# A change to a kernel

A Trainium2 kernel in raw Bass. Each change is traced through the code before it is run; then its result is given, and at the end why.

## The inputs

From the reference program:

~~~python
kernel_name = 'mk_vit_tower_d1_tok_img256_r4_701a72'
~~~

The reference program's inputs, by name, type and shape:

~~~text
x: float32 [2, 1, 1024, 64]
L0_tok_d_gamma_batched: float32 [1024, 1024]
L0_tok_Wq: float32 [64, 64]
L0_tok_bq: float32 [64]
L0_tok_Wk: float32 [64, 64]
L0_tok_bk: float32 [64]
L0_tok_Wv: float32 [64, 64]
L0_tok_bv: float32 [64]
L0_tok_Wo: float32 [64, 64]
L0_tok_bo: float32 [64]
L0_tok_prelu_a: float32 []
L0_attn_E: float32 [64, 256]
L0_attn_Dx: float32 [256, 64]
L0_attn_Dy: float32 [256, 64]
L0_ffn_gate_w: float32 [64, 8]
L0_ffn_gate_b: float32 [8]
L0_ffn_w1: float32 [8, 64, 256]
L0_ffn_b1: float32 [8, 256]
L0_ffn_w2: float32 [8, 256, 64]
L0_ffn_b2: float32 [8, 64]
~~~

## The kernel

This version passes the check below. Parts that the changes do not touch are left out, as marked.

~~~python
import concourse.bass as bass
from concourse import mybir
from contextlib import ExitStack
B, T, D = 2, 1024, 64
N = 256
NE, F = 8, 256
P = 128
NT = T // P
HALF = T // 2
CAP = (5 * B * T) // (4 * NE)
SLOTS = NE * CAP
KS = CAP // 64
PAIRS = NE // 2
DECAY = 0.97
TILE_DECAY = DECAY ** P
WARM = 6
WARM_BLOCKS, WARM_BLOCK = 5, 8
LN_EPS, L1_EPS = 1e-5, 1e-12
BIG = 1e35
PROJ = [("wq", 2 * D), ("wk", 2 * D), ("wv", D), ("bq", 1), ("bk", 1), ("bv", D)]
PARAMS = [("wo", 2 * D), ("bo", D), ("dxt", N), ("dyt", N), ("et", 2 * D), ("a", 1), ("b1", 2 * NE), ("b2", PAIRS * D), ("gate", 2 * NE), ("gb", NE)]
CONSTS = [("ident", P), ("ident97", P), ("upper", P), ("tri", P), ("near", P), ("prev", P),
          ("grow", 1), ("decay", 1), ("first", NT * NE), ("base", NT * NE), ("halves", 2)]
def place(tau):
    return 2 * (tau % 4) + tau // 4
GROUPS = [(0, 0, 8), (1, 0, 4), (1, 4, 2), (1, 6, 2)]
RECURRENCE = ([("wo", 0, 9), ("prelu", 0, 20), ("centre", 0, 20), ("norm", 0, 30), ("norm", 1, 5), ("vt", 0, 16), ("vt", 1, 6)]
              + [("dx", n, 7) for n in range(4)]
              + [("usum", 0, 10), ("usum", 1, 10), ("clamp", 0, 22), ("beta", 0, 32), ("scan", 0, 13), ("at", 0, 26), ("scan", 1, 13),
                 ("at", 1, 24), ("wt", 0, 7), ("wt", 1, 7), ("grow", 0, 17), ("wt", 2, 7), ("wt", 3, 7)]
              + [("chunk", j, 6) for j in range(4)] + [("grow", 1, 13)] + [("chunk", j, 6) for j in range(4, NT)] + [("aT", 0, 20)] + [("dy", n, 9) for n in range(4)]
              + [("q", 0, 45), ("q", 1, 20), ("h2", 0, 22), ("h3", 0, 40), ("gate", 0, 30), ("slots", 0, 130)])
EXPERTS = [sum([[("xt", p, 10), ("up", p, 45), ("down", p, 20)] for p in range(PAIRS)], []) + [("gather", 0, 0)],
# ... lines 34 to 36 left out
MIXING_START = 10
MIXING_FILL = 8
def mixing_units(b):
    return ([("proj", b, i) for i in range(4)] + [("score", b, 0), ("score", b, 1), ("proj", b, 4)]
            + [("score", b, i) for i in range(2, 2 * NT)])
UNITS = {(b, name, i): n + b * (2 * NT + 5) for b in range(B) for n, (name, _, i) in enumerate(mixing_units(b))}
UNIT_LIST = sum([mixing_units(b) for b in range(B)], [])
def program_order():
    mixing = [[("x", b, 0), ("x", b, 1)] + mixing_units(b) + [("retained", b, 0)] for b in range(B)]
    at, timed = 0, []
# ... lines 47 to 49 left out
    end, at = at, MIXING_START
# ... lines 51 to 63 left out
ORDER = program_order()
def columns(table):
    at, out = 0, {}
    for name, width in table:
        out[name] = (at, at + width)
        at += width
    return out, at
ACOL, AWIDTH = columns(PROJ)
PCOL, PWIDTH = columns(PARAMS)
CCOL, CWIDTH = columns(CONSTS)
def build(nc, x2, wa, gammaT, params, consts, w1, w2, out, slots_in, slots_out):
    f32, f32r, bf16, i32 = mybir.dt.float32, mybir.dt.float32r, mybir.dt.bfloat16, mybir.dt.int32
    ALU = mybir.AluOpType
    ACT = mybir.ActivationFunctionType
    AX = mybir.AxisListType.X
    ctx = ExitStack()
    with ctx:
        def sb(name, shape, dt=f32):
            return ctx.enter_context(nc.sbuf_tensor(name, shape, dt))
        def pb(name, shape, dt=f32):
            return ctx.enter_context(nc.psum_tensor(name, shape, dt))
        def sem(name):
            return ctx.enter_context(nc.semaphore(name))
        def ts(j):
            return slice(j * P, (j + 1) * P)
        def hs(i):
            return slice(i * HALF, (i + 1) * HALF)
        def both(name, shape, dt=f32):
            return [sb(f"{name}_{b}", shape, dt) for b in range(B)]
        def small(name):
            return [sb(name, [P, NT, D]), small_room(name).rearrange("p (j d) -> p j d", d=D)]
        def flat(name):
            return [sb(name, [P, HALF]), small_room(name)]
        def small_room(name):
            k = small_used[0]
            small_used[0] += 1
            if k < NG:
                return gs[:, k, :]
            if k < NG + 4:
                return x_sb[(k - NG) // 2][:, hs(k % 2)]
            return sb(name + "_1", [P, HALF])[:, :]
        def in_gamma(name, shape, lo, pattern, **sizes):
            chunks = shape[1] * shape[2] // T
            view = gam[:, lo:lo + chunks, :] if pattern is None else gam[:, lo:lo + chunks, :].rearrange("p a t -> p (a t)").rearrange(pattern, **sizes)
            return [sb(name, shape), view]
        x_sb = both("x_sb", [P, T])
        x_hi = sb("x_hi", [P, T], f32r)
        x_lo = sb("x_lo", [P, T], f32r)
        wa_sb = sb("wa_sb", [P, AWIDTH])
        wa_hilo = sb("wa_hilo", [P, 5 * D], f32r)
        dx_hilo = sb("dx_hilo", [P, N], f32r)
        gam = sb("gam", [P, NT, T])
        par = sb("par", [P, PWIDTH])
        cst = sb("cst", [P, CWIDTH])
        warm = sb("warm", [P, HALF], bf16)
        w1_hilo = sb("w1_hilo", [P, NE, F], f32r)
        w2_sb = sb("w2_sb", [P, NE, 2, D])
        ones = sb("ones", [P, 1])
        ones8 = sb("ones8", [P, NT])
        junk = sb("junk", [P, 1])
        big = sb("big", [P, P])
        tri_bf = sb("tri_bf", [P, P], bf16)
        ones_bf = sb("ones_bf", [P, P], bf16)
        etc = sb("etc", [P, 2, D])
        et_mean = sb("et_mean", [P, 2])
        xbT_hi = sb("xbT_hi", [P, 2, KS, 2, D], f32r)
        xbT_lo = sb("xbT_lo", [P, 2, KS, 2, D], f32r)
        hm_all = sb("hm_all", [P, 8 * CAP])
        hm = hm_all[:, :].rearrange("p (a g c t) -> p a g c t", a=2, g=2, c=2)
        w1_raw = hm_all[:, 0:NE * F].rearrange("p (e f) -> p e f", e=NE)
        q_hi = sb("q_hi", [P, T], f32r)
        q_lo = sb("q_lo", [P, T], f32r)
        k_hilo = sb("k_hilo", [P, T], f32r)
        v_sb = sb("v_sb", [P, NT, D])
        NG = 6
        gs = sb("gs", [P, NG, HALF])
        small_used = [0]
        vh = [sb("vh", [P, T], f32r), q_hi]
        vl = [sb("vl", [P, T], f32r), q_lo]
        ret, aT, aT2, h3T = flat("ret"), flat("aT"), flat("aT2"), flat("h3T")
        y1, h, hc, sq, lb, lbc, pq = (small(n) for n in ("y1", "h", "hc", "sq", "lb", "lbc", "pq"))
        w = in_gamma("w_all", [P, 2, T], 0, None)
        yT = in_gamma("yT", [P, 2, T], 2, None)
        wT = in_gamma("wT", [P, NT, 2 * P], 4, "p (j n) -> p j n", n=2 * P)
        att = in_gamma("att", [P, NT, P], 6, "p (j t) -> p j t", t=P)
        state = in_gamma("state", [P, NT, 2 * D], 7, "p (j t) -> p j t", t=2 * D)
        y2 = [sq[b] for b in range(B)]
        vn = [att[b][:, :, :].rearrange("p j (g d) -> p j g d", g=2) for b in range(B)]
        flat_ = "p a t -> p (a t)"
        xb = [(w[0][:, :, :] if p == 3 else wT[0][:, :, :]).rearrange(flat_)[:, p % 3 * KS * P:(p % 3 + 1) * KS * P]
              .rearrange("p (k g d) -> p k g d", k=KS, g=2) for p in range(PAIRS)]
        yb_sb = yT[0][:, :, :].rearrange(flat_)[:, 0:PAIRS * KS * D].rearrange("p (a k d) -> p a k d", a=PAIRS, k=KS)
        fin = y1
        fpos, frep, fmask = sq[0], lbc[0], lb[0][:, :, :].bitcast(i32)
        h2c = both("h2c", [P, NT, D])
        h3 = both("h3", [P, NT, D])
        lg = both("lg", [P, NT, NE])
        ex = both("ex", [P, NT, NE])
        key = both("key", [P, NT, NE])
        oh = both("oh", [P, NT, NE], bf16)
        slot_i = both("slot_i", [P, NT], i32)
        yg = both("yg", [P, NT, D])
        NC = 40
        col_sb = both("col_sb", [P, NC, NT])
        ring2 = pb("S01", [P, T])
        S2 = pb("S2", [P, HALF])
        S = [ring2[:, 0:HALF], ring2[:, HALF:T], S2[:, :]]
        R = pb("R", [P, HALF])
        M0 = [pb("M0", [P, HALF]), S2]
        M3 = [pb("M3", [P, HALF]), R]
        AB = [pb("AB", [P, T]), ring2]
        ABh = [[AB[b][:, 0:HALF], AB[b][:, HALF:T]] for b in range(B)]
        def pcol(name, lo=0, hi=P):
            a, z = PCOL[name]
            return par[lo:hi, a:z]
        def ccol(name):
            a, z = CCOL[name]
            return cst[:, a:z]
        DXB = [[M0[b][:, :], M3[b][:, :], ABh[b][0], ABh[b][1]] for b in range(B)]
        DYB = [[ABh[b][0], ABh[b][1], M0[b][:, :], ABh[b][0]] for b in range(B)]
        XTB = AB[0][:, 0:KS * P]
        UPB = [[M0[0][:, :], ABh[0][0], ABh[0][1], M0[0][:, :]], [S2[:, :], ring2[:, 0:HALF], ring2[:, HALF:T], M0[0][:, :]]]
        DNB = [[M3[0][:, 0:CAP]], [R[:, 0:CAP], M3[0][:, 0:CAP]]]
        def over(col, n):
            return col.unsqueeze(2).to_broadcast([P, NT, n])
        d_x = [sem(f"d_x{b}") for b in range(B)]
        d_wa, d_par, d_cst, d_w1, d_w2 = (sem(n) for n in ("d_wa", "d_par", "d_cst", "d_w1", "d_w2"))
        d_gam = [sem(f"d_gam{i}") for i in range(NT)]
        d_zero, d_out = sem("d_zero"), sem("d_out")
        d_scatter = [sem(f"d_scatter{b}") for b in range(B)]
        d_xb = [[sem(f"d_xb{b}{p}") for p in range(PAIRS)] for b in range(B)]
        d_yb = [sem(f"d_yb{b}") for b in range(B)]
        d_gather = [sem(f"d_gather{g}") for g in range(len(GROUPS))]
        s_set = sem("s_set")
        s_bfc = sem("s_bfc")
        s_etc = sem("s_etc")
        s_whi, s_wlo = sem("s_whi"), sem("s_wlo")
        s_xhi, s_xlo = sem("s_xhi"), sem("s_xlo")
        s_proj, s_hi, s_lo, s_v = sem("s_proj"), sem("s_hi"), sem("s_lo"), sem("s_v")
        s_score, s_gs, s_gv = sem("s_score"), sem("s_gs"), sem("s_gv")
        s_ret, s_mix, s_y = sem("s_ret"), sem("s_mix"), sem("s_y")
        s_hc, s_hsq = sem("s_hc"), sem("s_hsq")
        s_var = [sem(f"s_var{k}") for k in range(5)]
        s_root = [sem(f"s_root{k}") for k in range(5)]
        s_r = sem("s_r")
        s_vn2 = sem("s_vn2")
        s_vn, s_vt, s_vhi, s_vlo = sem("s_vn"), sem("s_vt"), sem("s_vhi"), sem("s_vlo")
        s_dx, s_u, s_us = sem("s_dx"), sem("s_u"), sem("s_us")
        s_usum, s_cm, s_m, s_beta = sem("s_usum"), sem("s_cm"), sem("s_m"), sem("s_beta")
        s_abc, s_w = sem("s_abc"), sem("s_w")
        s_cl, s_lb = sem("s_cl"), sem("s_lb")
# ... lines 215 to 219 left out
        s_dy, s_yy = sem("s_dy"), sem("s_yy")
        s_q, s_qsq, s_p = sem("s_q"), sem("s_qsq"), sem("s_p")
        s_h2, s_h2sq, s_h3 = sem("s_h2"), sem("s_h2sq"), sem("s_h3")
        s_h3t, s_h3tev = sem("s_h3t"), sem("s_h3tev")
        s_lg, s_lgev, s_dl, s_ex = sem("s_lg"), sem("s_lgev"), sem("s_dl"), sem("s_ex")
        s_oh, s_cum, s_cumev, s_slot = sem("s_oh"), sem("s_cum"), sem("s_cumev"), sem("s_slot")
        s_xt, s_xthi, s_xtlo = sem("s_xt"), sem("s_xthi"), sem("s_xtlo")
        s_up, s_hma, s_hmd = sem("s_up"), sem("s_hma"), sem("s_hmd")
        s_dn, s_yb = sem("s_dn"), sem("s_yb")
        s_fin = sem("s_fin")
        s_chain = sem("s_chain")
        s_pchain = sem("s_pchain")
        SET_WARM, SET_ZERO, SET_BIG = 1, 3, 5
        block = ctx.enter_context(nc.Block())
        @block.sync
        def _(sp):
            sp.dma_start(wa_sb[:, :], wa).then_inc(d_wa, 16)
            sp.dma_start(x_sb[0][:, :], x2[0]).then_inc(d_x[0], 16)
            for i in range(NT):
                sp.dma_start(gam[:, i, :], gammaT[i]).then_inc(d_gam[i], 16)
            sp.dma_start(x_sb[1][:, :], x2[1]).then_inc(d_x[1], 16)
            sp.dma_start(par[:, :], params).then_inc(d_par, 16)
            sp.dma_start(cst[:, :], consts).then_inc(d_cst, 16)
            for g in range(2):
                sp.dma_start(w1_raw[D * g:D * g + D, :, :], w1.rearrange("e d f -> d e f")).then_inc(d_w1, 16)
            sp.dma_start(w2_sb[:, :, :, :], w2.rearrange("e (c p) d -> p e c d", c=2)).then_inc(d_w2, 16)
            sp.wait_ge(s_set, SET_ZERO)
            for b in range(B):
                rows = slots_in[b].rearrange("(p r) d -> p (r d)", p=P)
                for k in range(4):
                    sp.dma_start(rows[:, k * CAP:(k + 1) * CAP], yg[b][:, 0:KS, :].rearrange("p j d -> p (j d)")).then_inc(d_zero, 16)
            for b in range(B):
                sp.wait_ge(d_scatter[b], 16 * NT)
                if b > 0:
                    sp.wait_ge(s_xt, PAIRS * b)
                src = slots_in[b].rearrange("(g e p k) d -> g e p k d", g=2, e=PAIRS, p=64)
                for p in range(PAIRS):
                    for g in range(2):
                        for twice in range(2):
                            sp.dma_start(xb[p][64 * g:64 * g + 64, :, twice, :], src[g, p]).then_inc(d_xb[b][p], 16)
                dst = slots_out[b].rearrange("(g e p k) d -> g e p (k d)", g=2, e=PAIRS, p=64)
                for p in range(PAIRS):
                    sp.wait_ge(s_yb, PAIRS * b + p + 1)
                    for g in range(2):
                        sp.dma_start(dst[g, p], yb_sb[64 * g:64 * g + 64, p, :, :].rearrange("p k d -> p (k d)")).then_inc(d_yb[b], 16)
            for n, (b, first, tiles) in enumerate(GROUPS):
                sp.wait_ge(s_fin, n + 1)
                for f in range(2):
                    lo, hi = f * HALF + first // 2 * P, f * HALF + (first + tiles) // 2 * P
                    sp.dma_start(out[b, lo:hi, :].rearrange("(j p) d -> p j d", p=P),
                                 fin[b][:, first + f:first + tiles:2, :]).then_inc(d_out, 16)
            sp.wait_ge(d_out, 16 * 2 * len(GROUPS))
        @block.gpsimd
        def _(pool):
            nc.gpsimd.memset(warm[:, :], 0.0).then_inc(s_set, 1)
            for b in range(B):
                nc.gpsimd.memset(yg[b][:, :, :], 0.0).then_inc(s_set, 1)
            nc.gpsimd.memset(ones[:, :], 1.0).then_inc(s_set, 1)
            nc.gpsimd.memset(big[:, :], BIG).then_inc(s_set, 1)
            def scaled_l(b, i):
                c = col_sb[b]
                pool.wait_ge(s_cl, b + 1)
                nc.gpsimd.tensor_tensor(lbc[b][:, :, :], hc[b][:, :, :], over(c[:, 21, :], D), ALU.mult).then_inc(s_lb, 1)
                nc.gpsimd.tensor_tensor(lb[b][:, :, :], hc[b][:, :, :], over(c[:, 20, :], D), ALU.mult).then_inc(s_lb, 1)
            def scatter(b, i):
                if b == 0:
                    pool.wait_ge(d_zero, 16 * 4 * B)
                pool.wait_ge(s_slot, b + 1)
                pool.wait_ge(s_h3, b + 1)
                for j in range(NT):
                    nc.gpsimd.indirect_dma_start(
                        slots_in[b], bass.IndirectOffsetOnAxis(ap=slot_i[b][:, j:j + 1], axis=0),
                        h3[b][:, j, :], None, bounds_check=SLOTS - 1, oob_is_err=False).then_inc(d_scatter[b], 16)
            def gather(b, i):
                pool.wait_ge(s_set, SET_ZERO)
                pool.wait_ge(d_zero, 16 * 4 * B)
                pool.wait_ge(d_yb[b], 16 * 2 * PAIRS)
                for n, (gb, first, tiles) in enumerate(GROUPS):
                    if gb != b:
                        continue
                    for j in range(first, first + tiles):
                        nc.gpsimd.indirect_dma_start(
                            yg[b][:, j, :], None, slots_out[b],
                            bass.IndirectOffsetOnAxis(ap=slot_i[b][:, j:j + 1], axis=0),
                            bounds_check=SLOTS - 1, oob_is_err=False).then_inc(d_gather[n], 16)
            def second_copy(b, i):
                if i == 0:
                    pool.wait_ge(s_r, b + 1)
                    nc.gpsimd.tensor_tensor(vn[b][:, :, 1, :], hc[b][:, :, :], over(col_sb[b][:, 4, :], D), ALU.mult).then_inc(s_vn2, 1)
            mine = {"norm": second_copy, "clamp": scaled_l, "slots": scatter, "gather": gather}
            for stage, b, i in ORDER:
                if stage in mine:
                    mine[stage](b, i)
        @block.scalar
        def _(act):
            fn = nc.scalar.activation
            def split(b, i):
                if b == 0 and i == 0:
                    act.wait_ge(d_wa, 16)
                    fn(wa_hilo[:, :], wa_sb[:, 0:5 * D], ACT.Copy).then_inc(s_whi, 1)
                act.wait_ge(d_x[b], 16)
                if b > 0:
                    act.wait_ge(s_proj, 5 * b)
                fn(x_hi[:, hs(i)], x_sb[b][:, hs(i)], ACT.Copy).then_inc(s_xhi, 1)
            def proj(b, i):
                if i == 4:
                    return
                act.wait_ge(s_proj, 5 * b + i + 1)
                dst, bias = (q_hi, ACOL["bq"][0]) if i % 2 == 0 else (k_hilo, ACOL["bk"][0])
                fn(dst[:, hs(i // 2)], S[UNITS[b, "proj", i] % 3], ACT.Identity, bias=wa_sb[:, bias:bias + 1]).then_inc(s_hi, 1)
            def retained(b, i):
                act.wait_ge(s_gv, NT * (b + 1))
                fn(ret[b][:, :], R[:, :], ACT.Copy).then_inc(s_ret, 1)
                if b == 0:
                    act.wait_ge(d_par, 16)
                    fn(dx_hilo[:, :], pcol("dxt"), ACT.Copy).then_inc(s_whi, 1)
                else:
                    act.wait_ge(d_w1, 32)
                    fn(w1_hilo[:, :, :], w1_raw, ACT.Copy).then_inc(s_whi, 1)
            def half_root(b, k):
                c = col_sb[b]
                act.wait_ge(s_var[k], b + 1)
                fn(c[:, 30 + k, :], c[:, 25 + k, :], ACT.Sqrt, scale=0.25).then_inc(s_root[k], 1)
            def centre(b, i):
                act.wait_ge(s_hc, b + 1)
                fn(sq[b][:, :, :], hc[b][:, :, :], ACT.Square).then_inc(s_hsq, 1)
            def norm(b, k):
                half_root(b, k)
            def vt(b, i):
                act.wait_ge(s_vt, 2 * b + i + 1)
                fn(vh[b][:, hs(i)], ABh[b][i], ACT.Copy).then_inc(s_vhi, 1)
            def dx(b, n):
                act.wait_ge(s_dx, 4 * b + n + 1)
                fn(w[b][:, n % 2, hs(n // 2)], DXB[b][n], ACT.Relu).then_inc(s_u, 1)
            def turned(b, g):
                act.wait_ge(s_wt, 4 * b + g + 1)
                tiles = 2 if g < 3 else 1
                fn(wT[b][:, 2 * g:2 * g + tiles, :].rearrange("p j n -> p (j n)"),
                   ABh[b][g % 2][:, 0:tiles * 2 * P], ACT.Copy).then_inc(s_wtev, 1)
            def aT_(b, i):
                act.wait_ge(s_a, b + 1)
                fn(aT2[b][:, :], M0[b][:, :], ACT.Square).then_inc(s_aev, 1)
                fn(aT[b][:, :], M0[b][:, :], ACT.Copy).then_inc(s_aev, 1)
                half_root(b, 2)
            def q(b, i):
                if i == 0:
                    act.wait_ge(s_q, b + 1)
                    fn(sq[b][:, :, :].rearrange("p j d -> p (j d)"), M3[b][:, :], ACT.Square).then_inc(s_qsq, 1)
                else:
                    half_root(b, 3)
            def h2(b, i):
                act.wait_ge(s_h2, b + 1)
                fn(sq[b][:, :, :], h2c[b][:, :, :], ACT.Square).then_inc(s_h2sq, 1)
            def h3_(b, i):
                half_root(b, 4)
                act.wait_ge(s_h3t, b + 1)
                fn(h3T[b][:, :], ABh[b][0], ACT.Copy).then_inc(s_h3tev, 1)
            act.wait_ge(s_set, SET_WARM)
            fn(junk[:, :], warm[:, 0:1], ACT.Sqrt)
            def slots_split(b, p):
                n = PAIRS * b + p
                act.wait_ge(s_xt, n + 1)
                if n >= 2:
                    act.wait_ge(s_up, 4 * n - 4)
                fn(xbT_hi[:, n % 2, :, :, :].rearrange("d k g s -> d (k g s)"), XTB, ACT.Copy).then_inc(s_xthi, 1)
            def up(b, p):
                n = PAIRS * b + p
                for g in range(2):
                    act.wait_ge(s_up, 4 * n + 2 * g + 1)
                    if n >= 2:
                        act.wait_ge(s_dn, n - 1)
                    a = PCOL["b1"][0] + 2 * (p + PAIRS * g)
                    fn(hm[:, n % 2, g, 0, :], UPB[b][2 * g][:, 0:CAP], ACT.Relu, bias=par[:, a:a + 1]).then_inc(s_hma, 1)
            def slots(b, i):
                if b == B - 1:
                    for a in range(B):
                        act.wait_ge(s_dl, a + 1)
                        fn(ex[a][:, :, :], lg[a][:, :, :], ACT.Exp).then_inc(s_ex, 1)
# ... lines 398 to 403 left out
        def _(dve):
            count = [0]
            def link(ins):
                count[0] += 1
                ins.then_inc(s_chain, 1)
                dve.wait_ge(s_chain, count[0])
            tt, tsc, stt = nc.vector.tensor_tensor, nc.vector.tensor_scalar, nc.vector.scalar_tensor_tensor
            reduce = nc.vector.tensor_reduce
            def inverse_root(b, k, dst, signal=None):
                c = col_sb[b]
                v, half, r0, t = c[:, 25 + k, :], c[:, 30 + k, :], c[:, 35, :], c[:, 36, :]
                dve.wait_ge(s_root[k], b + 1)
                link(nc.vector.reciprocal(r0, half))
                link(tt(t, r0, v, ALU.mult))
                link(stt(t, t, 0.25, half, ALU.mult, ALU.add))
                if signal is None:
                    link(nc.vector.reciprocal(dst, t))
                else:
                    nc.vector.reciprocal(dst, t).then_inc(signal, 1)
                    dve.wait_ge(signal, b + 1)
            def low(dst, src, hi, half=slice(0, P)):
                return tt(dst[half, :], src[half, :], hi[half, :].bitcast(f32), ALU.subtract)
            upper = slice(D, P)
            def split(b, i):
                if b == 0 and i == 0:
                    dve.wait_ge(s_whi, 1)
                    low(wa_hilo[:, :], wa_sb[:, 0:5 * D], wa_hilo[:, :], upper).then_inc(s_wlo, 1)
                dve.wait_ge(s_xhi, 2 * b + i + 1)
                low(x_lo[:, hs(i)], x_sb[b][:, hs(i)], x_hi[:, hs(i)]).then_inc(s_xlo, 1)
            def proj(b, i):
                src = S[UNITS[b, "proj", i] % 3]
                if i == 4:
                    dve.wait_ge(s_proj, 5 * b + 5)
                    bv = wa_sb[:, ACOL["bv"][0]:ACOL["bv"][1]].unsqueeze(1).to_broadcast([P, NT, D])
                    tt(v_sb[:, :, :], src.rearrange("p (j d) -> p j d", d=D), bv, ALU.add).then_inc(s_v, 1)
                    return
                dve.wait_ge(s_hi, 4 * b + i + 1)
                if i % 2 == 0:
                    a = ACOL["bq"][0]
                    stt(q_lo[:, hs(i // 2)], src, wa_sb[:, a:a + 1], q_hi[:, hs(i // 2)].bitcast(f32), ALU.add, ALU.subtract).then_inc(s_lo, 1)
                else:
                    a = ACOL["bk"][0]
                    stt(k_hilo[D:P, hs(i // 2)], src[D:P, :], wa_sb[D:P, a:a + 1], k_hilo[D:P, hs(i // 2)].bitcast(f32),
                        ALU.add, ALU.subtract).then_inc(s_lo, 1)
            def score(b, i):
                s, f = divmod(i, 2)
                n = 2 * NT * b + i
                dve.wait_ge(d_gam[s], 16)
                dve.wait_ge(s_score, n + 1)
                if n >= NG:
                    dve.wait_ge(s_gv, (n - NG) // 2 + 1)
                tt(gs[:, n % NG, :], S[UNITS[b, "score", i] % 3], gam[:, s, hs(f)], ALU.mult).then_inc(s_gs, 1)
            def retained(b, i):
                if b > 0:
                    dve.wait_ge(s_whi, 3)
                    low(w1_hilo[:, :, :], w1_raw, w1_hilo[:, :, :], upper).then_inc(s_wlo, 1)
                    return
                dve.wait_ge(s_whi, 2)
                low(dx_hilo[:, :], pcol("dxt"), dx_hilo[:, :], upper).then_inc(s_wlo, 1)
                dve.wait_ge(d_cst, 16)
                dve.wait_ge(d_par, 16)
                nc.vector.tensor_copy(tri_bf[:, :], ccol("tri")).then_inc(s_bfc, 1)
                nc.vector.memset(ones_bf[:, :], 1.0).then_inc(s_bfc, 1)
                et = pcol("et").rearrange("p (c d) -> p c d", c=2)
                link(reduce(et_mean[:, :], et, AX, ALU.add))
                link(tsc(et_mean[:, :], et_mean[:, :], 1.0 / D, None, ALU.mult))
                tt(etc[:, :, :], et, et_mean[:, :].unsqueeze(2).to_broadcast([P, 2, D]), ALU.subtract).then_inc(s_etc, 1)
            def prelu(b, i):
                dve.wait_ge(s_mix, b + 1)
                bo = pcol("bo").unsqueeze(1).to_broadcast([P, NT, D])
                tt(y1[b][:, :, :], M0[b][:, :].rearrange("p (j d) -> p j d", d=D), bo, ALU.add).then_inc(s_y, 1)
                dve.wait_ge(s_y, b + 1)
                link(tsc(y2[b][:, :, :], y1[b][:, :, :], 0.0, pcol("a"), ALU.min, ALU.mult))
                link(stt(h[b][:, :, :], y1[b][:, :, :], 0.0, y2[b][:, :, :], ALU.max, ALU.add))
            def centre(b, i):
                c = col_sb[b]
                link(reduce(c[:, 0, :], h[b][:, :, :], AX, ALU.add))
                link(tsc(c[:, 1, :], c[:, 0, :], 1.0 / D, None, ALU.mult))
                tt(hc[b][:, :, :], h[b][:, :, :], over(c[:, 1, :], D), ALU.subtract).then_inc(s_hc, 1)
            def norm(b, k):
                c = col_sb[b]
                if k == 0:
                    dve.wait_ge(s_hsq, b + 1)
                    link(reduce(c[:, 2, :], sq[b][:, :, :], AX, ALU.add))
                    tsc(c[:, 25, :], c[:, 2, :], 1.0 / D, LN_EPS, ALU.mult, ALU.add).then_inc(s_var[0], 1)
                    tsc(c[:, 3, :], c[:, 2, :], 1.0 / D, None, ALU.mult)
                    dve.wait_ge(s_var[0], b + 1)
                    inverse_root(b, 0, c[:, 4, :], s_r)
                    tt(vn[b][:, :, 0, :], hc[b][:, :, :], over(c[:, 4, :], D), ALU.mult).then_inc(s_vn, 1)
                else:
                    link(tt(c[:, 5, :], c[:, 4, :], c[:, 4, :], ALU.mult))
                    link(tt(c[:, 5, :], c[:, 5, :], c[:, 3, :], ALU.mult))
                    tsc(c[:, 26, :], c[:, 5, :], LN_EPS, None, ALU.add).then_inc(s_var[1], 1)
                    dve.wait_ge(s_var[1], b + 1)
            def vt(b, i):
                dve.wait_ge(s_vhi, 2 * b + i + 1)
                low(vl[b][:, hs(i)], ABh[b][i], vh[b][:, hs(i)]).then_inc(s_vlo, 1)
            def dx(b, n):
                if n % 2 == 0:
                    return
                f = n // 2
                dve.wait_ge(s_u, 4 * b + n + 1)
                tt(yT[b][:, 0, hs(f)], w[b][:, 0, hs(f)], w[b][:, 1, hs(f)], ALU.add).then_inc(s_us, 1)
            def usum(b, i):
                if i == 0:
                    return
                c = col_sb[b]
                inverse_root(b, 1, c[:, 6, :])
                link(tt(c[:, 7, :], c[:, 4, :], c[:, 6, :], ALU.mult))
                dve.wait_ge(s_usum, b + 1)
                cm = c[:, 8, :].rearrange("p (f j) -> p j f", f=2)
                link(tsc(cm, M3[b][:, 0:NT].rearrange("p (j f) -> p j f", f=2), 1.0 / L1_EPS, 1.0, ALU.mult, ALU.min))
                nc.vector.tensor_tensor_scan(c[:, 9, :], ones8[:, :], c[:, 8, :], 0.0, ALU.mult, ALU.add).then_inc(s_cm, 1)
            def clamp(b, i):
                c = col_sb[b]
                U = M3[b][:, 0:NT]
                M = M3[b][:, NT:2 * NT].rearrange("p (f j) -> p j f", f=2)
# ... lines 521 to 526 left out
                link(stt(c[:, 20, :], c[:, 7, :], ccol("grow"), c[:, 11, :], ALU.mult, ALU.mult))
                tsc(c[:, 21, :], c[:, 20, :], TILE_DECAY, None, ALU.mult).then_inc(s_cl, 1)
                link(tsc(c[:, 12, :], c[:, 11, :], ccol("decay"), None, ALU.mult))
            def scan(b, i):
                dve.wait_ge(s_abc, b + 1)
                lo, hi = (1, HALF) if i == 0 else (HALF, T)
                for n in range(2):
                    nc.vector.tensor_tensor_scan(w[b][:, n, lo:hi], AB[b][:, lo - 1:hi - 1], w[b][:, n, lo:hi],
                                                 w[b][:, n, lo - 1:lo], ALU.mult, ALU.add).then_inc(s_w, 1)
            def at(b, i):
                mask = ccol("upper").unsqueeze(1).to_broadcast([P, 4, P])
                dve.wait_ge(s_at, 2 * b + i + 1)
                src = (M0 if i == 0 else M3)[b][:, :].rearrange("p (j t) -> p j t", t=P)
                tt(att[b][:, 4 * i:4 * i + 4, :], src, mask, ALU.mult).then_inc(s_att, 1)
            def grow(b, i):
                dve.wait_ge(s_c, 2 * b + i + 1)
                for j in range(4 * i, min(4 * i + 4, NT - 1)):
                    products = M3[b][:, (j % 4) * 2 * D:(j % 4 + 1) * 2 * D]
                    if j == 0:
                        nc.vector.tensor_copy(state[b][:, 1, :], products).then_inc(s_st, 1)
                    else:
                        dve.wait_ge(s_st, (NT - 1) * b + j)
                        stt(state[b][:, j + 1, :], state[b][:, j, :], TILE_DECAY, products, ALU.mult, ALU.add).then_inc(s_st, 1)
            def aT_(b, i):
                c = col_sb[b]
                link(tt(c[:, 13, :], c[:, 12, :], c[:, 12, :], ALU.mult))
                dve.wait_ge(s_sa, b + 1)
                tt(c[:, 14, :], c[:, 13, :], M3[b][:, 0:NT], ALU.mult).then_inc(s_saev, 1)
                dve.wait_ge(s_saev, b + 1)
                tsc(c[:, 27, :], c[:, 14, :], 1.0 / D, LN_EPS, ALU.mult, ALU.add).then_inc(s_var[2], 1)
            def dy(b, n):
                dve.wait_ge(s_dy, 4 * b + n + 1)
                stt(yT[b][:, n % 2, hs(n // 2)], DYB[b][n], 0.0, w[b][:, n % 2, hs(n // 2)], ALU.max, ALU.mult).then_inc(s_yy, 1)
            def q(b, i):
                c = col_sb[b]
                if i == 0:
# ... lines 563 to 568 left out
                    link(tt(c[:, 18, :], c[:, 18, :], c[:, 17, :], ALU.mult))
                    tsc(c[:, 28, :], c[:, 18, :], 1.0 / D, LN_EPS, ALU.mult, ALU.add).then_inc(s_var[3], 1)
                    dve.wait_ge(s_var[3], b + 1)
                else:
                    inverse_root(b, 3, c[:, 19, :])
                    link(tt(c[:, 19, :], c[:, 19, :], c[:, 16, :], ALU.mult))
                    tt(pq[b][:, :, :], M3[b][:, :].rearrange("p (j d) -> p j d", d=D), over(c[:, 19, :], D), ALU.mult).then_inc(s_p, 1)
            def h2(b, i):
                c = col_sb[b]
                dve.wait_ge(s_p, b + 1)
                tt(h2c[b][:, :, :], hc[b][:, :, :], pq[b][:, :, :], ALU.add).then_inc(s_h2, 1)
                dve.wait_ge(s_h2sq, b + 1)
                link(reduce(c[:, 22, :], sq[b][:, :, :], AX, ALU.add))
                tsc(c[:, 29, :], c[:, 22, :], 1.0 / D, LN_EPS, ALU.mult, ALU.add).then_inc(s_var[4], 1)
                dve.wait_ge(s_var[4], b + 1)
            def h3_(b, i):
                c = col_sb[b]
                inverse_root(b, 4, c[:, 23, :])
                tt(h3[b][:, :, :], h2c[b][:, :, :], over(c[:, 23, :], D), ALU.mult).then_inc(s_h3, 1)
# ... lines 588 to 615 left out
            def probabilities(b, i):
                for b in range(B):
                    c = col_sb[b]
                    dve.wait_ge(s_ex, b + 1)
                    link(reduce(c[:, 0, :], ex[b][:, :, :], AX, ALU.add))
                    link(nc.vector.reciprocal(c[:, 2, :], c[:, 0, :]))
                    link(tt(fin[b][:, :, :], h2c[b][:, :, :], over(c[:, 1, :], D), ALU.add))
            def slots_split(b, p):
                n = PAIRS * b + p
                dve.wait_ge(s_xthi, n + 1)
                flat_ = "d k g s -> d (k g s)"
                low(xbT_lo[:, n % 2, :, :, :].rearrange(flat_), XTB, xbT_hi[:, n % 2, :, :, :].rearrange(flat_)).then_inc(s_xtlo, 1)
            def up(b, p):
                n = PAIRS * b + p
                for g in range(2):
                    dve.wait_ge(s_up, 4 * n + 2 * g + 2)
                    if n >= 2:
                        dve.wait_ge(s_dn, n - 1)
                    a = PCOL["b1"][0] + 2 * (p + PAIRS * g) + 1
                    tsc(hm[:, n % 2, g, 1, :], UPB[b][2 * g + 1][:, 0:CAP], par[:, a:a + 1], 0.0, ALU.add, ALU.max).then_inc(s_hmd, 1)
            def down(b, p):
                dve.wait_ge(s_dn, PAIRS * b + p + 1)
                if b > 0:
                    dve.wait_ge(d_yb[b - 1], 16 * 2 * PAIRS)
                a = PCOL["b2"][0] + p * D
                b2 = par[:, a:a + D].unsqueeze(1).to_broadcast([P, KS, D])
                src = DNB[b][p % len(DNB[b])].rearrange("p (k d) -> p k d", d=D)
                tt(yb_sb[:, p, :, :], src, b2, ALU.add).then_inc(s_yb, 1)
            def finish(_, n):
                b, first, tiles = GROUPS[n]
# ... lines 646 to 666 left out
        def _(pe):
            mm = nc.tensor.matmul
            def bank_free(n):
                if n < 3:
                    return
                name, b, i = UNIT_LIST[n - 3]
                if name == "score":
                    pe.wait_ge(s_gs, 2 * NT * b + i + 1)
                elif i == 4:
                    pe.wait_ge(s_v, b + 1)
                else:
                    pe.wait_ge(s_lo, 4 * b + i + 1)
            def twice(dst, hilo, hi, lo):
                mm(dst, hilo, hi, start=True, stop=False)
                return mm(dst, hilo, lo, start=False, stop=True)
            def proj(b, i):
                if i == 0:
                    pe.wait_ge(s_wlo, 1)
                if i in (0, 2):
                    pe.wait_ge(s_xlo, 2 * b + i // 2 + 1)
                n = UNITS[b, "proj", i]
                bank_free(n)
                if i < 4:
                    last = twice(S[n % 3], wa_hilo[:, (i % 2) * P:(i % 2 + 1) * P], x_hi[:, hs(i // 2)], x_lo[:, hs(i // 2)])
                else:
                    wv = wa_hilo[:, 4 * D:5 * D]
                    for j in range(NT):
                        mm(S[n % 3][:, j * D:(j + 1) * D], x_hi[:, ts(j)], wv, start=True, stop=False)
                        last = mm(S[n % 3][:, j * D:(j + 1) * D], x_lo[:, ts(j)], wv, start=False, stop=True)
                last.then_inc(s_proj, 1)
            def retained_part(b, s):
                if s == 0:
                    pe.wait_ge(s_v, b + 1)
                if s == 0 and b > 0:
                    pe.wait_ge(s_ret, b)
                pe.wait_ge(s_gs, 16 * b + 2 * s + 2)
                for f in range(2):
                    last = mm(R[D * f:D * f + D, :], v_sb[:, s, :], gs[:, (16 * b + 2 * s + f) % NG, :],
                              start=(s == 0), stop=(s == NT - 1))
                last.then_inc(s_gv, 1)
            def score(b, i):
                s, f = divmod(i, 2)
                if i in (0, 1, NT):
                    pe.wait_ge(s_lo, 4 * b + {0: 2, 1: 3, NT: 4}[i])
                n = UNITS[b, "score", i]
                bank_free(n)
                twice(S[n % 3], k_hilo[:, ts(s)], q_hi[:, hs(f)], q_lo[:, hs(f)]).then_inc(s_score, 1)
                if f == 1 and s >= 1:
                    retained_part(b, s - 1)
            def retained(b, i):
                retained_part(b, NT - 1)
            def wo(b, i):
                pe.wait_ge(s_ret, b + 1)
                if b == 0:
                    pe.wait_ge(d_par, 16)
                    pe.wait_ge(d_cst, 16)
                    pe.wait_ge(s_set, SET_BIG)
                for j in range(4):
                    last = mm(M0[b][:, ts(j)], ret[b][:, ts(j)], pcol("wo"), start=True, stop=True)
                last.then_inc(s_mix, 1)
            def vt(b, i):
                pe.wait_ge(s_vn, b + 1)
                pe.wait_ge(s_vn2, b + 1)
                for tau in range(4 * i, 4 * i + 4):
                    tile = vn[b][:, place(tau), :, :].rearrange("p g d -> p (g d)")
                    last = nc.tensor.transpose(ABh[b][i][:, ts(tau % 4)], tile, ccol("ident"))
                last.then_inc(s_vt, 1)
            def dx(b, n):
                f, c = divmod(n, 2)
                if n == 0:
                    pe.wait_ge(s_wlo, 2)
                    pe.wait_ge(s_y, b + 1)
                if c == 0:
                    pe.wait_ge(s_vlo, 2 * b + f + 1)
                twice(DXB[b][n], dx_hilo[:, ts(c)], vh[b][:, hs(f)], vl[b][:, hs(f)]).then_inc(s_dx, 1)
            def usum(b, i):
                pe.wait_ge(s_us, 2 * b + i + 1)
                pe.wait_ge(s_u, 4 * b + 2)
                for tau in range(4 * i, 4 * i + 4):
                    last = mm(M3[b][:, place(tau):place(tau) + 1], yT[b][:, 0, ts(tau)], ones[:, :], start=True, stop=True)
                if i == 1:
                    last.then_inc(s_usum, 1)
            def clamp(b, i):
                pe.wait_ge(s_cm, b + 1)
                cm, run = col_sb[b][:, 8, :], col_sb[b][:, 9, :]
                mm(M3[b][:, NT:2 * NT], ccol("near"), cm, start=True, stop=False)
                mm(M3[b][:, NT + 1:2 * NT], ccol("prev"), cm[:, 0:NT - 1], start=False, stop=False)
                mm(M3[b][:, NT + 2:2 * NT], big[:, :], run[:, 0:NT - 2], start=False, stop=True).then_inc(s_m, 1)
            def beta(b, i):
                pe.wait_ge(s_beta, b + 1)
                pe.wait_ge(s_u, 4 * b + 4)
                for tau in range(NT):
                    k = place(tau)
                    last = mm(ABh[b][tau // 4][:, ts(tau % 4)], col_sb[b][:, 11, k:k + 1].to_broadcast([P, P]), ccol("ident97"),
                              start=True, stop=True)
                last.then_inc(s_abc, 1)
# ... lines 763 to 773 left out
            def turned(b, g):
                if g >= 2:
                    pe.wait_ge(s_wtev, 4 * b + g - 1)
                else:
                    pe.wait_ge(s_w, 4 * b + 4)
                for j in range(2 * g, min(2 * g + 2, NT - 1)):
                    for c in range(2):
                        at_ = (j % 2) * 2 * P + c * P
                        last = nc.tensor.transpose(ABh[b][g % 2][:, at_:at_ + P], w[b][:, c, ts(j)], ccol("ident"))
                last.then_inc(s_wt, 1)
            def grow(b, i):
                if i == 0:
                    pe.wait_ge(s_att, 2 * b + 2)
                    pe.wait_ge(s_lb, 2 * b + 1)
                else:
                    pe.wait_ge(s_st, (NT - 1) * b + 4)
# ... lines 790 to 795 left out
            def chunk(b, j):
# ... lines 797 to 799 left out
                dst = M0[b][D * f:D * f + D, ts(j % 4)]
                pe.wait_ge(s_lb, 2 * b + 2)
                last = mm(dst, lb[b][:, place(j), :], att[b][:, j, :], start=True, stop=(j == 0))
                if j > 0:
# ... lines 804 to 808 left out
            def aT_(b, i):
                pe.wait_ge(s_aev, 2 * b + 1)
                pe.wait_ge(s_st, (NT - 1) * (b + 1))
                for j in range(4):
                    last = mm(M3[b][:, 2 * j:2 * j + 2], aT2[b][:, ts(j)], ccol("halves"), start=True, stop=True)
                last.then_inc(s_sa, 1)
            def dy(b, n):
                f, c = divmod(n, 2)
                if n == 0:
                    pe.wait_ge(s_aev, 2 * b + 2)
                    pe.wait_ge(s_wtev, 4 * b + 4)
                if n == 3:
                    pe.wait_ge(s_yy, 4 * b + 1)
                a = PCOL["dyt"][0] + c * P
                mm(DYB[b][n], par[D * f:D * f + D, a:a + P], aT[b][D * f:D * f + D, :], start=True, stop=True).then_inc(s_dy, 1)
            def q(b, i):
                if i == 1:
# ... lines 826 to 834 left out
            def h3_(b, i):
                pe.wait_ge(s_h3, b + 1)
                for j in range(4):
                    last = nc.tensor.transpose(ABh[b][0][:, ts(j)], h3[b][:, 2 * j:2 * j + 2, :].rearrange("p f d -> p (f d)"), ccol("ident"))
                last.then_inc(s_h3t, 1)
            def gates(b, i):
                pe.wait_ge(s_h3tev, b + 1)
                pe.wait_ge(s_p, b + 1)
                pe.wait_ge(s_qsq, b + 1)
                for j in range(4):
                    last = mm(M3[b][:, 2 * j * NE:(2 * j + 2) * NE], h3T[b][:, ts(j)], pcol("gate"), start=True, stop=True)
                last.then_inc(s_lg, 1)
            def slots(b, i):
                pe.wait_ge(s_bfc, 2)
                pe.wait_ge(s_oh, b + 1)
# ... lines 850 to 861 left out
                last.then_inc(s_cum, 1)
            pe.wait_ge(s_set, SET_WARM)
            for i in range(WARM):
                mm(M0[0][:, :], warm[:, 0:P], warm[:, :], start=True, stop=True)
            def keep_warm(b, i):
                if i == 0:
                    pe.wait_ge(s_h3tev, B)
                for k in range(WARM_BLOCK):
                    mm(ring2[:, 0:HALF], warm[:, 0:P], warm[:, :], start=True, stop=True)
            def hidden_read(unit):
                pe.wait_ge(s_hma if unit % 2 == 0 else s_hmd, unit // 2 + 1)
# ... lines 873 to 877 left out
                    hidden_read(4 * n - 3)
                    hidden_read(4 * n - 2)
                else:
                    pe.wait_ge(s_xtlo, n)
                pe.wait_ge(d_xb[b][p], 64)
                for k in range(KS):
                    tile = xb[p][:, k, :, :].rearrange("p g d -> p (g d)")
                    last = nc.tensor.transpose(XTB[:, k * P:(k + 1) * P], tile, ccol("ident"))
                last.then_inc(s_xt, 1)
            def up(b, p):
                n = PAIRS * b + p
                if p == 0:
                    pe.wait_ge(s_wlo, 3)
                    pe.wait_ge(s_cumev, b + 1)
                    pe.wait_ge(s_lgev, b + 1)
                pe.wait_ge(s_xtlo, n + 1)
                for g in range(2):
                    for c in range(2):
                        u = 2 * g + c
                        if u == 0 and n > 0 and (b == 0 or p == 0):
                            hidden_read(4 * n - 1)
                        elif u == 3 and (b == 0 or p == 0):
                            hidden_read(4 * n if b == 0 else 4 * n - 1)
                        elif b > 0 and p > 0:
                            hidden_read(4 * n + u - 4)
                        twice(UPB[b][u][:, 0:CAP], w1_hilo[:, p + PAIRS * g, ts(c)],
                              xbT_hi[:, n % 2, :, g, :], xbT_lo[:, n % 2, :, g, :]).then_inc(s_up, 1)
# ... lines 905 to 922 left out
            for stage, b, i in ORDER:
                if stage in mine:
                    mine[stage](b, i)
def constants(np):
    out = np.zeros((P, CWIDTH), np.float32)
    def put(name, value):
        out[:, CCOL[name][0]:CCOL[name][1]] = value
    s, t = np.arange(P)[:, None], np.arange(P)[None, :]
# ... lines 931 to 934 left out
    def power(k):
        return np.where(k >= 3, BIG, (DECAY / L1_EPS) ** np.clip(k, 0, 2).astype(np.float64))
# ... lines 937 to 945 left out
def kernel(**inputs):
# ... lines 947 to 960 left out
    gammaT = g["L0_tok_d_gamma_batched"].T.reshape(NT, P, T)
    params = np.zeros((P, PWIDTH), f)
    def put(name, value, hi=P):
        params[0:hi, PCOL[name][0]:PCOL[name][1]] = value
    def on_both_halves(w):
        out = np.zeros((2 * w.shape[0], 2 * w.shape[1]), f)
        out[:w.shape[0], :w.shape[1]] = w
        out[w.shape[0]:, w.shape[1]:] = w
        return out
    put("wo", on_both_halves(g["L0_tok_Wo"]))
    put("gate", on_both_halves(g["L0_ffn_gate_w"]))
    put("gb", g["L0_ffn_gate_b"][None, :])
    put("bo", g["L0_tok_bo"][None, :])
    put("dxt", np.concatenate([g["L0_attn_Dx"].T] * 2, axis=0))
    put("dyt", np.concatenate([g["L0_attn_Dy"].T] * 2, axis=0))
    put("et", g["L0_attn_E"].T.reshape(2, P, D).transpose(1, 0, 2).reshape(P, 2 * D))
    put("a", g["L0_tok_prelu_a"].reshape(1, 1))
    put("b1", g["L0_ffn_b1"].reshape(NE * 2, P).T)
    b2 = g["L0_ffn_b2"].reshape(2, 1, PAIRS * D)
    put("b2", np.broadcast_to(b2, (2, 64, PAIRS * D)).reshape(P, PAIRS * D))
    arrays = {"x2": x2, "wa": wa, "gammaT": gammaT, "params": params, "consts": constants(np),
              "w1": g["L0_ffn_w1"], "w2": g["L0_ffn_w2"]}
    arrays = {n: np.ascontiguousarray(a, dtype=f) for n, a in arrays.items()}
    nc = bacc.Bacc("TRN2", target_bir_lowering=False, num_devices=1)
    f32 = mybir.dt.float32
    aps = {n: nc.dram_tensor(n, a.shape, f32, kind="ExternalInput").ap() for n, a in arrays.items()}
    out = nc.dram_tensor("out", (B, T, D), f32, kind="ExternalOutput").ap()
    slots_in = [nc.dram_tensor(f"slots_in{b}", (SLOTS, D), f32, kind="Internal").ap() for b in range(B)]
    slots_out = [nc.dram_tensor(f"slots_out{b}", (SLOTS, D), f32, kind="Internal").ap() for b in range(B)]
# ... lines 990 to 993 left out
~~~

## The check

Each version is built for the chip and then run in the instruction-level simulator with its race detector on. The run must end, and the outputs must be finite and agree with the reference within bounds. A version can fail by a data race, a semaphore race, a deadlock, NaN or inf, wrong values, a read of memory that it has not written, or a refusal by the build. The simulator fills memory that was never written with NaN and refuses most reads of bytes that still belong to an earlier tile. The race detector takes semaphore waits and drains, with what follows from them, as order. Queue order serves between TensorE's matmuls and transposes, except in the row-tile case below; on another engine it does not order a compute instruction's write after an earlier compute instruction's read, whatever the distance. It also counts as data races, when nothing orders them, two engines on one PSUM bank and 32-partition quadrant, reads included; two matmuls from different row tiles of one tiling mode into one bank and quadrant; and two Pool instructions in which different Q7 cores both read or both write the same 16 partitions, the cores being counted from each operand's start partition. A wait on an engine's compute instruction covers its earlier compute instructions. Most reads of SBUF or PSUM bytes last written under another tensor's name are refused, padding included.

## Change 1, to the kernel above

~~~diff
--- before.py
+++ after.py
@@ -18,7 +18,7 @@
 LN_EPS, L1_EPS = 1e-5, 1e-12
 BIG = 1e35
 PROJ = [("wq", 2 * D), ("wk", 2 * D), ("wv", D), ("bq", 1), ("bk", 1), ("bv", D)]
-PARAMS = [("wo", 2 * D), ("bo", D), ("dxt", N), ("dyt", N), ("et", 2 * D), ("a", 1), ("b1", 2 * NE), ("b2", PAIRS * D), ("gate", 2 * NE), ("gb", NE)]
+PARAMS = [("wo", 2 * D), ("bo", 2 * D), ("dxt", N), ("dyt", N), ("et", 2 * D), ("a", 1), ("b1", 2 * NE), ("b2", PAIRS * D), ("gate", 2 * NE), ("gb", NE)]
 CONSTS = [("ident", P), ("ident97", P), ("upper", P), ("tri", P), ("near", P), ("prev", P),
           ("grow", 1), ("decay", 1), ("first", NT * NE), ("base", NT * NE), ("halves", 2)]
 def place(tau):
@@ -119,6 +119,7 @@
         w1_hilo = sb("w1_hilo", [P, NE, F], f32r)
         w2_sb = sb("w2_sb", [P, NE, 2, D])
         ones = sb("ones", [P, 1])
+        ones_row = sb("ones_row", [1, P])
         ones8 = sb("ones8", [P, NT])
         junk = sb("junk", [P, 1])
         big = sb("big", [P, P])
@@ -141,19 +142,17 @@
         vh = [sb("vh", [P, T], f32r), q_hi]
         vl = [sb("vl", [P, T], f32r), q_lo]
         ret, aT, aT2, h3T = flat("ret"), flat("aT"), flat("aT2"), flat("h3T")
-        y1, h, hc, sq, lb, lbc, pq = (small(n) for n in ("y1", "h", "hc", "sq", "lb", "lbc", "pq"))
+        fin, h, hc, sq, lb, lbc, pq = (small(n) for n in ("fin", "h", "hc", "sq", "lb", "lbc", "pq"))
         w = in_gamma("w_all", [P, 2, T], 0, None)
         yT = in_gamma("yT", [P, 2, T], 2, None)
         wT = in_gamma("wT", [P, NT, 2 * P], 4, "p (j n) -> p j n", n=2 * P)
         att = in_gamma("att", [P, NT, P], 6, "p (j t) -> p j t", t=P)
         state = in_gamma("state", [P, NT, 2 * D], 7, "p (j t) -> p j t", t=2 * D)
-        y2 = [sq[b] for b in range(B)]
         vn = [att[b][:, :, :].rearrange("p j (g d) -> p j g d", g=2) for b in range(B)]
         flat_ = "p a t -> p (a t)"
         xb = [(w[0][:, :, :] if p == 3 else wT[0][:, :, :]).rearrange(flat_)[:, p % 3 * KS * P:(p % 3 + 1) * KS * P]
               .rearrange("p (k g d) -> p k g d", k=KS, g=2) for p in range(PAIRS)]
         yb_sb = yT[0][:, :, :].rearrange(flat_)[:, 0:PAIRS * KS * D].rearrange("p (a k d) -> p a k d", a=PAIRS, k=KS)
-        fin = y1
         fpos, frep, fmask = sq[0], lbc[0], lb[0][:, :, :].bitcast(i32)
         h2c = both("h2c", [P, NT, D])
         h3 = both("h3", [P, NT, D])
@@ -198,6 +197,7 @@
         s_bfc = sem("s_bfc")
         s_etc = sem("s_etc")
         s_whi, s_wlo = sem("s_whi"), sem("s_wlo")
+        s_w1lo = sem("s_w1lo")
         s_xhi, s_xlo = sem("s_xhi"), sem("s_xlo")
         s_proj, s_hi, s_lo, s_v = sem("s_proj"), sem("s_hi"), sem("s_lo"), sem("s_v")
         s_score, s_gs, s_gv = sem("s_score"), sem("s_gs"), sem("s_gv")
@@ -229,7 +229,7 @@
         s_fin = sem("s_fin")
         s_chain = sem("s_chain")
         s_pchain = sem("s_pchain")
-        SET_WARM, SET_ZERO, SET_BIG = 1, 3, 5
+        SET_WARM, SET_ZERO, SET_BIG = 1, 3, 6
         block = ctx.enter_context(nc.Block())
         @block.sync
         def _(sp):
@@ -275,12 +275,15 @@
             for b in range(B):
                 nc.gpsimd.memset(yg[b][:, :, :], 0.0).then_inc(s_set, 1)
             nc.gpsimd.memset(ones[:, :], 1.0).then_inc(s_set, 1)
+            nc.gpsimd.memset(ones_row[:, :], 1.0).then_inc(s_set, 1)
             nc.gpsimd.memset(big[:, :], BIG).then_inc(s_set, 1)
             def scaled_l(b, i):
                 c = col_sb[b]
                 pool.wait_ge(s_cl, b + 1)
                 nc.gpsimd.tensor_tensor(lbc[b][:, :, :], hc[b][:, :, :], over(c[:, 21, :], D), ALU.mult).then_inc(s_lb, 1)
+                pool.wait_ge(s_lb, 2 * b + 1)
                 nc.gpsimd.tensor_tensor(lb[b][:, :, :], hc[b][:, :, :], over(c[:, 20, :], D), ALU.mult).then_inc(s_lb, 1)
+                pool.wait_ge(s_lb, 2 * b + 2)
             def scatter(b, i):
                 if b == 0:
                     pool.wait_ge(d_zero, 16 * 4 * B)
@@ -306,7 +309,18 @@
                 if i == 0:
                     pool.wait_ge(s_r, b + 1)
                     nc.gpsimd.tensor_tensor(vn[b][:, :, 1, :], hc[b][:, :, :], over(col_sb[b][:, 4, :], D), ALU.mult).then_inc(s_vn2, 1)
-            mine = {"norm": second_copy, "clamp": scaled_l, "slots": scatter, "gather": gather}
+                    pool.wait_ge(s_vn2, b + 1)
+            def split(b, i):
+                if b > 0:
+                    pool.wait_ge(s_xhi, 2 * b + i + 1)
+                    nc.gpsimd.tensor_tensor(x_lo[:, hs(i)], x_sb[b][:, hs(i)], x_hi[:, hs(i)].bitcast(f32), ALU.subtract).then_inc(s_xlo, 1)
+                    pool.wait_ge(s_xlo, 2 * b + i + 1)
+            def retained(b, i):
+                if b > 0:
+                    pool.wait_ge(s_whi, 3)
+                    nc.gpsimd.tensor_tensor(w1_hilo[D:P, :, :], w1_raw[D:P, :, :], w1_hilo[D:P, :, :].bitcast(f32), ALU.subtract).then_inc(s_w1lo, 1)
+                    pool.wait_ge(s_w1lo, 1)
+            mine = {"x": split, "retained": retained, "norm": second_copy, "clamp": scaled_l, "slots": scatter, "gather": gather}
             for stage, b, i in ORDER:
                 if stage in mine:
                     mine[stage](b, i)
@@ -428,6 +442,8 @@
                 if b == 0 and i == 0:
                     dve.wait_ge(s_whi, 1)
                     low(wa_hilo[:, :], wa_sb[:, 0:5 * D], wa_hilo[:, :], upper).then_inc(s_wlo, 1)
+                if b > 0:
+                    return
                 dve.wait_ge(s_xhi, 2 * b + i + 1)
                 low(x_lo[:, hs(i)], x_sb[b][:, hs(i)], x_hi[:, hs(i)]).then_inc(s_xlo, 1)
             def proj(b, i):
@@ -455,8 +471,6 @@
                 tt(gs[:, n % NG, :], S[UNITS[b, "score", i] % 3], gam[:, s, hs(f)], ALU.mult).then_inc(s_gs, 1)
             def retained(b, i):
                 if b > 0:
-                    dve.wait_ge(s_whi, 3)
-                    low(w1_hilo[:, :, :], w1_raw, w1_hilo[:, :, :], upper).then_inc(s_wlo, 1)
                     return
                 dve.wait_ge(s_whi, 2)
                 low(dx_hilo[:, :], pcol("dxt"), dx_hilo[:, :], upper).then_inc(s_wlo, 1)
@@ -470,11 +484,10 @@
                 tt(etc[:, :, :], et, et_mean[:, :].unsqueeze(2).to_broadcast([P, 2, D]), ALU.subtract).then_inc(s_etc, 1)
             def prelu(b, i):
                 dve.wait_ge(s_mix, b + 1)
-                bo = pcol("bo").unsqueeze(1).to_broadcast([P, NT, D])
-                tt(y1[b][:, :, :], M0[b][:, :].rearrange("p (j d) -> p j d", d=D), bo, ALU.add).then_inc(s_y, 1)
+                y, below = M0[b][:, :].rearrange("p (j d) -> p j d", d=D), sq[b][:, :, :]
+                link(tsc(below, y, 0.0, pcol("a"), ALU.min, ALU.mult))
+                stt(h[b][:, :, :], y, 0.0, below, ALU.max, ALU.add).then_inc(s_y, 1)
                 dve.wait_ge(s_y, b + 1)
-                link(tsc(y2[b][:, :, :], y1[b][:, :, :], 0.0, pcol("a"), ALU.min, ALU.mult))
-                link(stt(h[b][:, :, :], y1[b][:, :, :], 0.0, y2[b][:, :, :], ALU.max, ALU.add))
             def centre(b, i):
                 c = col_sb[b]
                 link(reduce(c[:, 0, :], h[b][:, :, :], AX, ALU.add))
@@ -722,7 +735,8 @@
                     pe.wait_ge(d_cst, 16)
                     pe.wait_ge(s_set, SET_BIG)
                 for j in range(4):
-                    last = mm(M0[b][:, ts(j)], ret[b][:, ts(j)], pcol("wo"), start=True, stop=True)
+                    mm(M0[b][:, ts(j)], ret[b][:, ts(j)], pcol("wo"), start=True, stop=False)
+                    last = mm(M0[b][:, ts(j)], ones_row[0:1, :], pcol("bo", 0, 1), start=False, stop=True)
                 last.then_inc(s_mix, 1)
             def vt(b, i):
                 pe.wait_ge(s_vn, b + 1)
@@ -887,7 +901,7 @@
             def up(b, p):
                 n = PAIRS * b + p
                 if p == 0:
-                    pe.wait_ge(s_wlo, 3)
+                    pe.wait_ge(s_w1lo, 1)
                     pe.wait_ge(s_cumev, b + 1)
                     pe.wait_ge(s_lgev, b + 1)
                 pe.wait_ge(s_xtlo, n + 1)
@@ -970,7 +984,7 @@
     put("wo", on_both_halves(g["L0_tok_Wo"]))
     put("gate", on_both_halves(g["L0_ffn_gate_w"]))
     put("gb", g["L0_ffn_gate_b"][None, :])
-    put("bo", g["L0_tok_bo"][None, :])
+    put("bo", np.concatenate([g["L0_tok_bo"]] * 2)[None, :])
     put("dxt", np.concatenate([g["L0_attn_Dx"].T] * 2, axis=0))
     put("dyt", np.concatenate([g["L0_attn_Dy"].T] * 2, axis=0))
     put("et", g["L0_attn_E"].T.reshape(2, P, D).transpose(1, 0, 2).reshape(P, 2 * D))
~~~

### Trace

1. The hunks, in order.
 - PARAMS: `bo` widens from 64 to 128 columns, which moves later offsets of `par`.
 - New `ones_row` [1,128] f32 in SBUF.
 - `y1` and `y2` go; `fin` takes the `small` slot of `y1`.
 - New semaphore `s_w1lo`; `SET_BIG` goes 5 to 6; one more Pool memset.
 - Pool: self-waits on `s_lb`, `s_vn2`; new `split` (x_lo for b=1, `s_xlo`) and `retained` (w1_hilo[D:P], `s_w1lo`).
 - DVE: loses x_lo for b=1 and the w1 low part.
 - `prelu` reads M0 twice and writes sq and h, then `s_y`.
 - PE `wo`: a K=1 bias matmul accumulates into M0[b].
 - PE `up` waits `s_w1lo`; the host concatenates `bo` twice.

2. Params layout. `PCOL` and `PWIDTH` come from the one table, so the later offsets move together. `put("bo", np.concatenate([...] * 2)[None, :])` is [1,128] broadcast into 128 columns, which fits. `pcol("bo", 0, 1)` is par[0:1] with 128 columns. Each `ts(j)` of M0 holds two 64-wide blocks, and the doubled bias gives both the same `bo`. The values agree with the former broadcast over [P, NT, D].

3. Space. x_sb, x_hi and x_lo take 16384 B. wa, wa_hilo and dx_hilo add 3848 (20232); gam 32768 (53000); par 1193 columns 4772 (57772); cst 3600 (61372); warm 1024 and w1_hilo 8192 (70588); w2 4096 and the ones family with junk 552 (75236); big, tri_bf, ones_bf, etc, et_mean 1544 (76780). xbT adds 10240, hm 10240, q/k 12288, v 2048, gs 12288 (123884). vh, vl add 8192, flats 8192, smalls with pq_1 16384 (156652), the in_gamma copies 32768 (189420), h2c and h3 8192, the remaining small ones about 8512: about 206124 B. The limit is about 208 KiB; over 6 KiB remain.

4. `s_set` counts: warm 1, yg 2 and 3, ones 4, ones_row 5, big 6. SET_WARM=1 and SET_ZERO=3 keep their meaning. `pe.wait_ge(s_set, SET_BIG)` at 6 in `wo(0)` covers ones_row before its first read; `wo(1)` follows on the same queue. `d_par` is waited there too.

5. Bias matmul. For j=0: `mm(M0[b][:, ts(j)], ret..., pcol("wo"), start=True, stop=False)` and then K=1 with `start=False, stop=True`. The first clears the bank's bits and sets columns 0..127 in all four quadrants; the second finds them set and adds. For j=1 the new start clears the whole bank's bits, as the Trainium skill's PSUM page says, but the j=0 group is already complete and its data stay. j=3 is the same; `last` is the final bias matmul, so `s_mix` covers all eight. Both operands are f32 in SBUF, start at partition 0, and the output is 128×128 in one bank.
 Do K=128 and K=1 collide as row tiles? Every K=1 product sits at row 0, and every K=128 product uses all 128 rows, so among these no two different row tiles of one mode meet in M0. The check counts different row tiles of one tiling mode; queue order serves the rest. No conflict is shown.

6. `prelu`. `tsc(below, y, 0.0, pcol("a"), ALU.min, ALU.mult)` has one PSUM tensor and one SBUF pointer scalar. `stt(h, y, 0.0, below, max, add)` has one PSUM and one SBUF tensor, so the one-PSUM-input rule holds. `link` orders below before its read; `dve.wait_ge(s_y, b + 1)` orders h before `centre`. The result is max(y,0)+a·min(y,0).
 Could PE overwrite M0 early? `dx` n=0 waits `s_y`, now attached to the second M0 read, and the first is already waited. ACT writes sq only after `s_hc`, behind both. Closed.

7. Aliases. `small_room` counts: ret 0, aT 1, aT2 2, h3T 3, fin 4, h 5, hc 6, sq 7, lb 8, lbc 9, pq 10. So fin[1]=gs[4], h[1]=gs[5], hc[1] and sq[1] lie in x_sb[0], lb[1] and lbc[1] in x_sb[1]. Positions are unchanged. fin is written whole in `probabilities`, under name gs for b=1. PE reads of gs ended before `s_gv` 16, `s_ret` 2, `s_mix` 2, which DVE waited in prelu(1). sq[1] overwrites x_sb[0]; its readers finished before `s_xhi` 2 and `s_xlo` 2, waited upstream of that same chain. `finish` is partly left out.

8. Pool `split`, b=1, i=0: it waits `s_xhi` 3. ACT produced that after `d_x[1]` and `s_proj` 5, so x_sb[1] has landed and PE has finished reading x_lo of b=0. Then `s_xlo` goes 2 to 3; i=1 waits `s_xhi` 4 and gives 4.
 Can DVE's and Pool's increments of one semaphore confuse a wait? PE met `s_xlo` 2 in proj(0,2), before `s_proj` 5, before Pool may start. DVE's two increments are thus ordered before Pool's. PE waits 3 and 4 for b=1 match Pool's own writes. No semaphore race.
 Later Pool writes lb[1], lbc[1] over x_sb[1]: its own reads are waited by `pool.wait_ge(s_xlo, 2 * b + i + 1)`, ACT's by `s_xhi`. Closed.

9. Pool `retained`, b=1: `s_whi` 3 comes from ACT after `d_w1` 32, so w1_raw and the high part exist. All operands are SBUF and begin at partition 64, in place, element for element, so each core reads what it writes itself.
 By the check's counting, core 0 now serves partitions 64..79, which core 4 serves in full-width instructions. Are the neighbours ordered? Before it, `split` ends on a self-wait that covers the memsets too, and `norm` and `clamp` now end on self-waits whichever come between. After it, `pool.wait_ge(s_w1lo, 1)` holds the queue. Closed by that line.
 Readers: PE `up` waits `s_w1lo` 1, and through Pool's `s_whi` wait it also has the lower half. hm overwrites w1_raw only after `s_up`, hence after Pool's read. The remaining `s_wlo` waits printed are 1 and 2, and DVE still gives both.

10. Waits on ACT removed on DVE: `s_xhi` 3, 4 and `s_whi` 3. DVE's later use of S banks rests on `s_hi`, `s_proj`, `s_score`; of R as M3[1] on PE, which waited `s_ret` 2; of hm on `s_up`. None needs the lost waits.

11. Deadlock? Pool now blocks at x(1) and retained(1). Their inputs come from ACT in the same ORDER entry and from PE work of earlier entries: `s_proj` 5, `s_gv` 16. Pool, ACT, DVE and PE walk the one ORDER, so the printed waits among them point backwards or into the same entry. `program_order` is partly left out, but interleaving keeps that property. The Pool self-waits follow their own increments: `s_lb` 1 and 2, then 3 and 4; `s_vn2` 1, 2.

12. Numerics: x_lo and w1 low parts are the same f32 subtraction into f32r, computed on Pool. Pool has no PSUM operand in any new instruction.

13. No fault was met. The riskiest new access is the partition-64 Pool write of w1_hilo, closed by the self-waits around it and by `pe.wait_ge(s_w1lo, 1)`; next is the K=1 accumulation into M0, closed by queue order and set bits. The forecast is a pass, with some doubt about the row-tile accounting of mixed K.

Verdict before the run: it passes the check (chance of passing: 83 in 100).

### Result

The version passed the check.

## Why change 1 passed

A near version failed with a data race:

~~~text
RaceCondition: Serialization hazard (Pool instruction with Q7 core 4 reading SBUF partitions 64-79 then Pool instruction with Q7 core 0 reading SBUF partitions 64-79): the earlier instruction is Pool instruction #16 and engine Pool is only synchronized with Pool instructions through #14 when the current instruction issues; two Q7 cores both reading, or both writing, the same 16 SBUF partitions at the same time can corrupt data and hang the Pool engine (seen on trn2 hardware). Make the Pool engine wait for the earlier instruction's completion before it issues the current one.
Earlier instruction:
[cut]
~~~

From that version to this one:

~~~diff
--- before.py
+++ after.py
@@ -282,5 +282,7 @@
                 pool.wait_ge(s_cl, b + 1)
                 nc.gpsimd.tensor_tensor(lbc[b][:, :, :], hc[b][:, :, :], over(c[:, 21, :], D), ALU.mult).then_inc(s_lb, 1)
+                pool.wait_ge(s_lb, 2 * b + 1)
                 nc.gpsimd.tensor_tensor(lb[b][:, :, :], hc[b][:, :, :], over(c[:, 20, :], D), ALU.mult).then_inc(s_lb, 1)
+                pool.wait_ge(s_lb, 2 * b + 2)
             def scatter(b, i):
                 if b == 0:
@@ -308,12 +310,15 @@
                     pool.wait_ge(s_r, b + 1)
                     nc.gpsimd.tensor_tensor(vn[b][:, :, 1, :], hc[b][:, :, :], over(col_sb[b][:, 4, :], D), ALU.mult).then_inc(s_vn2, 1)
+                    pool.wait_ge(s_vn2, b + 1)
             def split(b, i):
                 if b > 0:
                     pool.wait_ge(s_xhi, 2 * b + i + 1)
                     nc.gpsimd.tensor_tensor(x_lo[:, hs(i)], x_sb[b][:, hs(i)], x_hi[:, hs(i)].bitcast(f32), ALU.subtract).then_inc(s_xlo, 1)
+                    pool.wait_ge(s_xlo, 2 * b + i + 1)
             def retained(b, i):
                 if b > 0:
                     pool.wait_ge(s_whi, 3)
                     nc.gpsimd.tensor_tensor(w1_hilo[D:P, :, :], w1_raw[D:P, :, :], w1_hilo[D:P, :, :].bitcast(f32), ALU.subtract).then_inc(s_w1lo, 1)
+                    pool.wait_ge(s_w1lo, 1)
             mine = {"x": split, "retained": retained, "norm": second_copy, "clamp": scaled_l, "slots": scatter, "gather": gather}
             for stage, b, i in ORDER:
~~~

The riskiest place is the new Pool instruction on `w1_hilo[D:P, :, :]`, the only printed Pool compute instruction whose operands start at partition 64. By the check's counting, core 0 serves partitions 64–79 there, while core 4 serves them in the instructions that start at partition 0. Queue order does not separate the two, and the check rejects two such reads or two such writes unless a wait or an explicit drain orders them.

The near version shows this: core 4 reading partitions 64–79, Pool #16, then core 0 reading them. The second is `retained`. The message does not name the first. The `x_lo` split is already ordered there: `s_whi` 3 follows `s_gv` 16 on ACT, and PE reached that count only after `s_xlo` 4. So #16 is likely batch 0's `second_copy` or `scaled_l`, interleaved before `retained`; the full ORDER is not printed.

In the passing version those end on `pool.wait_ge(s_vn2, b + 1)` and `pool.wait_ge(s_lb, 2 * b + 2)`, so whichever precedes is complete. After `retained`, `pool.wait_ge(s_w1lo, 1)` keeps the next full-width instruction from overlapping it. The rule comes from the check and the message; the Trainium skill's GPSIMD page adds that consecutive Pool instructions are no barrier between cores.

On a chip. No chip run of this version is shown, and a pass in the simulator leaves that open.

The trace in hindsight. The forecast was right. Step 9 decided it: it found the core 4 to core 0 change and closed both sides with the self-waits, whichever instruction comes between. The near run confirms that hazard. One detail is false: step 11 puts `s_gv` 16 in PE work of earlier entries, but PE raises it in `retained_part(b, NT - 1)`, in the same `retained` entry; its conclusion, backwards or into the same entry, still holds. The recount agrees: `par` has 1193 columns, the SBUF sum is 206124 B, leaving over 6 KiB of about 208 KiB, and `big` brings `s_set` to 6. The result settles, for the check, the doubt of steps 5 and 13 about the K=1 matmul after K=128 in one bank. Step 11 leaned on `program_order`, partly left out, and step 7 left `finish` open; the run met no fault there.

To carry over. When a Pool compute instruction starts at another partition than its neighbours, recount the Q7 cores from its operands' start and check that a wait on completion or an explicit drain separates it from the Pool instructions, before and after it, with which different cores both read or both write the same 16 partitions.
